# Hand-synchronised two-layer attention kernel: five engine streams over interleaved blocks, a rolled 16-step steady state, and split-precision float32r matmuls

A Trainium2 kernel in raw Bass, reviewed for correctness before it was run.

## The reference

~~~python
import numpy as np
import jax
import jax.numpy as jnp
def _softmax(x, axis=-1):
    return jax.nn.softmax(x, axis=axis)
def _gelu(x):
    return jax.nn.gelu(x, approximate=True)
def _silu(x):
    return jax.nn.silu(x)
def _sigmoid(x):
    return jax.nn.sigmoid(x)
def _layernorm(x, axis=-1, eps=1e-05):
    m = jnp.mean(x, axis=axis, keepdims=True)
    v = jnp.var(x, axis=axis, keepdims=True)
    return (x - m) / jnp.sqrt(v + eps)
def _scatter_add(tgt, idx, src, axis=0):
    return tgt.at[idx].add(src)
def _segment_sum(src, seg, n):
    return jax.ops.segment_sum(src, seg, n)
kernel_name = 'mk_conv_seq_d2_conv_nchw256_r2_a24d8c'
def setup_inputs(seed: int=0):
    np.random.seed(seed)
    _w = jnp.asarray
    def _rec_inputs():
        import jax
        import jax.numpy as jnp
        _gk = jax.random.key(seed)
        x = 7.22e-05 + 1 * jax.random.normal(jax.random.fold_in(_gk, 1), (8, 128, 32, 32), jnp.float32)
        return x
    x = _rec_inputs()
    def _L0_conv_setup():
        import jax, jax.numpy as jnp
        import numpy as np
        C = 128
        def _conv1x1(x, w, b):
            return jnp.einsum('oc,bchw->bohw', w, x) + b[None, :, None, None]
        key = jax.random.key(seed)
        ks = jax.random.split(key, 10)
        scale = 1.0 / np.sqrt(C)
        inp = {'x': jax.random.normal(ks[0], (8, C, 32, 32), dtype=jnp.float32), 'theta_w': jax.random.uniform(ks[1], (C, C), jnp.float32, -scale, scale), 'theta_b': jax.random.uniform(ks[2], (C,), jnp.float32, -scale, scale), 'phi_w': jax.random.uniform(ks[3], (C, C), jnp.float32, -scale, scale), 'phi_b': jax.random.uniform(ks[4], (C,), jnp.float32, -scale, scale), 'g_w': jax.random.uniform(ks[5], (C, C), jnp.float32, -scale, scale), 'g_b': jax.random.uniform(ks[6], (C,), jnp.float32, -scale, scale), 'wz_w': jax.random.uniform(ks[7], (C, C), jnp.float32, -scale, scale), 'wz_b': jax.random.uniform(ks[8], (C,), jnp.float32, -scale, scale), 'w': jnp.float32(0.5)}
        return inp
    _L0_conv_all = _L0_conv_setup()
    _L0_conv_in = {k: v for k, v in _L0_conv_all.items() if k in ('theta_w', 'theta_b', 'phi_w', 'phi_b', 'g_w', 'g_b', 'wz_w', 'wz_b', 'w')}
    del _L0_conv_all
    def _L1_conv_setup():
        import jax, jax.numpy as jnp
        import numpy as np
        B, C, H, W = (4, 128, 32, 32)
        CK = C // 8
        key = jax.random.key(seed)
        ks = jax.random.split(key, 9)
        s = 0.02
        return {'x': jax.random.normal(ks[0], (B, C, H, W), dtype=jnp.float32), 'Wq': jax.random.normal(ks[1], (CK, C), dtype=jnp.float32) * s, 'bq': jnp.zeros((CK,), dtype=jnp.float32), 'Wk': jax.random.normal(ks[2], (CK, C), dtype=jnp.float32) * s, 'bk': jnp.zeros((CK,), dtype=jnp.float32), 'Wv': jax.random.normal(ks[3], (C, C), dtype=jnp.float32) * s, 'bv': jnp.zeros((C,), dtype=jnp.float32), 'gamma': jnp.asarray(0.01, dtype=jnp.float32), 'Wf': jax.random.normal(ks[4], (C, 2 * C), dtype=jnp.float32) * s, 'bf': jnp.zeros((C,), dtype=jnp.float32)}
    _L1_conv_all = _L1_conv_setup()
    _L1_conv_in = {k: v for k, v in _L1_conv_all.items() if k in ('Wq', 'bq', 'Wk', 'bk', 'Wv', 'bv', 'gamma', 'Wf', 'bf')}
    del _L1_conv_all
    return {'x': x, 'L0_conv_theta_w': _L0_conv_in['theta_w'], 'L0_conv_theta_b': _L0_conv_in['theta_b'], 'L0_conv_phi_w': _L0_conv_in['phi_w'], 'L0_conv_phi_b': _L0_conv_in['phi_b'], 'L0_conv_g_w': _L0_conv_in['g_w'], 'L0_conv_g_b': _L0_conv_in['g_b'], 'L0_conv_wz_w': _L0_conv_in['wz_w'], 'L0_conv_wz_b': _L0_conv_in['wz_b'], 'L0_conv_w': _L0_conv_in['w'], 'L1_conv_Wq': _L1_conv_in['Wq'], 'L1_conv_bq': _L1_conv_in['bq'], 'L1_conv_Wk': _L1_conv_in['Wk'], 'L1_conv_bk': _L1_conv_in['bk'], 'L1_conv_Wv': _L1_conv_in['Wv'], 'L1_conv_bv': _L1_conv_in['bv'], 'L1_conv_gamma': _L1_conv_in['gamma'], 'L1_conv_Wf': _L1_conv_in['Wf'], 'L1_conv_bf': _L1_conv_in['bf']}
def reference(x, L0_conv_theta_w, L0_conv_theta_b, L0_conv_phi_w, L0_conv_phi_b, L0_conv_g_w, L0_conv_g_b, L0_conv_wz_w, L0_conv_wz_b, L0_conv_w, L1_conv_Wq, L1_conv_bq, L1_conv_Wk, L1_conv_bk, L1_conv_Wv, L1_conv_bv, L1_conv_gamma, L1_conv_Wf, L1_conv_bf):
    import jax
    import jax.numpy as jnp
    def _L0_conv_ref(x, theta_w, theta_b, phi_w, phi_b, g_w, g_b, wz_w, wz_b, w):
        import jax, jax.numpy as jnp
        import numpy as np
        C = 128
        def _conv1x1(x, w, b):
            return jnp.einsum('oc,bchw->bohw', w, x) + b[None, :, None, None]
        B, Ch, H, W = x.shape
        N = H * W
        theta = _conv1x1(x, theta_w, theta_b).reshape(B, Ch, N)
        phi = _conv1x1(x, phi_w, phi_b).reshape(B, Ch, N)
        g = _conv1x1(x, g_w, g_b).reshape(B, Ch, N)
        scores = jnp.einsum('bcn,bcm->bnm', theta, phi)
        attn = jax.nn.softmax(scores, axis=-1)
        y = jnp.einsum('bnm,bcm->bnc', attn, g)
        y = y.reshape(B, Ch, H, W)
        z = (1.0 - w) * x + w * _conv1x1(y, wz_w, wz_b)
        return z
    def _L1_conv_ref(x, Wq, bq, Wk, bk, Wv, bv, gamma, Wf, bf):
        import jax, jax.numpy as jnp
        import numpy as np
        B, C, H, W = (4, 128, 32, 32)
        CK = C // 8
        b, c, h, w = x.shape
        n = h * w
        xf = x.reshape(b, c, n)
        q = jnp.einsum('oc,bcn->bon', Wq, xf) + bq[None, :, None]
        k = jnp.einsum('oc,bcn->bon', Wk, xf) + bk[None, :, None]
        v = jnp.einsum('oc,bcn->bon', Wv, xf) + bv[None, :, None]
        d_k = q.shape[1]
        att = jnp.einsum('bdi,bdj->bij', q, k) / jnp.sqrt(jnp.asarray(d_k, x.dtype))
        att = jax.nn.softmax(att, axis=-1)
        out = jnp.einsum('bcj,bij->bci', v, att).reshape(b, c, h, w)
        out = gamma * out
        cat = jnp.concatenate([out, x], axis=1)
        fused = jnp.einsum('oc,bchw->bohw', Wf, cat) + bf[None, :, None, None]
        return fused
    def _gn(v, G=32, eps=1e-05):
        B_, C_, H_, W_ = v.shape
        g = v.reshape(B_, G, C_ // G, H_, W_)
        m = jnp.mean(g, axis=(2, 3, 4), keepdims=True)
        s = jnp.var(g, axis=(2, 3, 4), keepdims=True)
        return ((g - m) / jnp.sqrt(s + eps)).reshape(v.shape)
    def _ln_c(v, eps=1e-06):
        m = jnp.mean(v, axis=1, keepdims=True)
        s = jnp.var(v, axis=1, keepdims=True)
        return (v - m) / jnp.sqrt(s + eps)
    def _ln_t(v, eps=1e-05):
        m = jnp.mean(v, axis=-1, keepdims=True)
        s = jnp.var(v, axis=-1, keepdims=True)
        return (v - m) / jnp.sqrt(s + eps)
    def _to_tokens(v):
        B_, C_, H_, W_ = v.shape
        return v.reshape(B_, C_, H_ * W_).transpose(0, 2, 1)
    def _from_tokens(t, like):
        B_, C_, H_, W_ = like.shape
        return t.transpose(0, 2, 1).reshape(B_, C_, H_, W_)
    x = _L0_conv_ref(x, L0_conv_theta_w, L0_conv_theta_b, L0_conv_phi_w, L0_conv_phi_b, L0_conv_g_w, L0_conv_g_b, L0_conv_wz_w, L0_conv_wz_b, L0_conv_w)
    x = _L1_conv_ref(x, L1_conv_Wq, L1_conv_bq, L1_conv_Wk, L1_conv_bk, L1_conv_Wv, L1_conv_bv, L1_conv_gamma, L1_conv_Wf, L1_conv_bf)
    return x
_drawn_inputs = setup_inputs
def setup_inputs(seed=0):
    import zlib
    import numpy as np
    out = dict(_drawn_inputs(seed))
    spreads = {'L1_conv_bq': (0.0, 2.0),
     'L1_conv_bk': (0.0, 2.0),
     'L1_conv_bv': (0.0, 2.0),
     'L1_conv_bf': (0.0, 0.1)}
    factors = {'L0_conv_phi_b': 64.0, 'L1_conv_Wq': 64.0, 'L1_conv_Wk': 64.0, 'L1_conv_Wv': 64.0}
    for name, (base, spread) in spreads.items():
        noise = np.random.default_rng([zlib.crc32(name.encode()), seed]).standard_normal(out[name].shape)
        drawn = base * np.exp(spread * noise) if base else spread * noise
        out[name] = jnp.asarray(drawn.astype(out[name].dtype))
    for name, factor in factors.items():
        out[name] = (out[name] * factor).astype(out[name].dtype)
    return out
~~~

## The kernel

A first version; none has passed the check yet.

The kernel runs a non-local attention layer and a second attention-and-fuse layer for eight batches in one launch. It interleaves half-batch blocks of the two layers so that every engine always has work. Operands are split into high and low float32r parts to recover near-fp32 products. `gamma`, `Wf` and `Wv` are folded into one value projection, and the softmax division is postponed until after the value matmul. A prologue and an epilogue surround a five-trip hardware loop whose semaphore targets advance linearly with `it`.

~~~python
from contextlib import ExitStack
import concourse.bass as bass
from concourse import mybir
B, C, N, CK = 8, 128, 1024, 16
P = 128
HALF = N // 2
TPB = HALF // P
KT = N // P
CPB = 4
ROW = 32
KROWS = 3 * ROW
BLOCKS = []
for _i in range(B + 2):
    if _i < B:
        BLOCKS.append((0, _i, 0))
    if 0 <= _i - 2:
        BLOCKS.append((1, _i - 2, 1))
    if _i < B:
        BLOCKS.append((0, _i, 1))
    if 0 <= _i - 1 < B:
        BLOCKS.append((1, _i - 1, 0))
UNITS = TPB * len(BLOCKS)
PERIOD = 16
LOOP_FROM, LOOP_TRIPS = 20, 5
LOOP_TO = LOOP_FROM + PERIOD * LOOP_TRIPS
LAST_STEP = UNITS + 7
def block_index(layer, b, h):
    return BLOCKS.index((layer, b, h))
def _schedule():
    at = {k: ([], []) for k in range(-1, LAST_STEP)}
    def put(k, when, *groups):
        at[k][when].extend(groups)
    put(-1, 0, ("theta", 0, 0), ("theta", 0, 1), ("phi", 0, 0), ("phi", 0, 1), ("setup", 0, 0))
    put(0, 0, ("g", 0, 0))
    put(1, 0, ("g", 0, 1))
    put(7, 1, ("theta", 1, 0), ("theta", 1, 1), ("phi", 1, 0), ("phi", 1, 1))
    put(10, 1, ("y", 0, 0))
    put(12, 0, ("z", 0, 0))
    put(13, 1, ("g", 1, 0), ("g", 1, 1))
    put(14, 1, ("y", 0, 1))
    put(15, 1, ("z", 0, 1), ("k", 0, 0), ("k", 0, 1), ("q", 0, 0))
    put(16, 0, ("theta", 2, 0), ("q", 0, 1))
    put(17, 0, ("theta", 2, 1), ("f", 0, 0))
    put(18, 0, ("phi", 2, 0), ("v", 0, 0))
    put(19, 0, ("phi", 2, 1), ("v", 0, 1), ("f", 0, 1))
    for i in range(2, B):
        k = LOOP_FROM + PERIOD * (i - 2)
        put(k, 0, ("y", i - 1, 0))
        put(k + 1, 1, ("z", i - 1, 0))
        put(k + 2, 0, ("g", i, 0))
        put(k + 3, 0, ("y", i - 1, 1), ("g", i, 1))
        put(k + 4, 1, ("z", i - 1, 1))
        put(k + 5, 0, ("r", i - 2, 0))
        put(k + 7, 1, ("k", i - 1, 0))
        put(k + 8, 0, ("k", i - 1, 1), ("q", i - 1, 0))
        put(k + 9, 0, ("f", i - 1, 0))
        put(k + 10, 0, ("q", i - 1, 1))
        if i + 1 < B:
            put(k + 11, 1, ("theta", i + 1, 0))
            put(k + 12, 0, ("theta", i + 1, 1), ("phi", i + 1, 0))
            put(k + 13, 0, ("phi", i + 1, 1))
        put(k + 13, 1, ("r", i - 2, 1))
        put(k + 14, 0, ("v", i - 1, 0))
        put(k + 15, 0, ("v", i - 1, 1), ("f", i - 1, 1))
    t = LOOP_FROM + PERIOD * (B - 2)
    put(t, 0, ("y", B - 1, 0))
    put(t + 1, 1, ("z", B - 1, 0))
    put(t + 2, 1, ("y", B - 1, 1))
    put(t + 3, 1, ("z", B - 1, 1), ("k", B - 1, 0), ("k", B - 1, 1), ("q", B - 1, 0))
    put(t + 4, 0, ("q", B - 1, 1))
    put(t + 5, 0, ("r", B - 2, 0))
    put(t + 7, 0, ("f", B - 1, 0))
    put(t + 8, 0, ("r", B - 2, 1))
    put(t + 9, 1, ("v", B - 1, 0), ("v", B - 1, 1))
    put(t + 11, 0, ("f", B - 1, 1))
    put(t + 12, 0, ("r", B - 1, 0))
    put(t + 16, 0, ("r", B - 1, 1))
    return at
SCHEDULE = _schedule()
ORDER = {}
for _k in range(-1, LAST_STEP):
    for _g in SCHEDULE[_k][0] + SCHEDULE[_k][1]:
        ORDER[_g] = len(ORDER)
GROUPS_PER_PERIOD = sum(len(SCHEDULE[k][0] + SCHEDULE[k][1]) for k in range(LOOP_FROM, LOOP_FROM + PERIOD))
SPLIT_X = {-1: 0, 2: 1, 14: 2, **{LOOP_FROM + PERIOD * (i - 2) + 9: i + 1 for i in range(2, B - 1)}}
KEEP_X = {-1: 0, 2: 1, **{LOOP_FROM + PERIOD * (i - 2) + 6: i for i in range(2, B)}}
LOAD_X = {-1: 0, 0: 1, 3: 2, **{LOOP_FROM + PERIOD * (i - 2) + 7: i + 1 for i in range(2, B - 1)}}
W_THETA, W_PHI, W_G, W_Z, W_F2, W_F1, W_V, W_Q = range(0, 8 * P, P)
W_K = W_Q + CK
W_COLS = 7 * P + 2 * CK
SPLIT_COLS = 5 * P
def build(nc, x, weights_t, columns, qk_bias, g_bias, gates, out):
    f32, f32r = mybir.dt.float32, mybir.dt.float32r
    ALU, ACT, AX = mybir.AluOpType, mybir.ActivationFunctionType, mybir.AxisListType
    with ExitStack() as ctx:
        def sb(name, shape, dt=f32):
            return ctx.enter_context(nc.sbuf_tensor(name, shape, dt))
        def sem(name):
            return ctx.enter_context(nc.semaphore(name))
        w_all = sb("w_all", [P, W_COLS])
        w_hi = sb("w_hi", [P, SPLIT_COLS], f32r)
        w_lo = sb("w_lo", [P, SPLIT_COLS], f32r)
        wqk = sb("wqk", [P, 2, 3, ROW])
        wqk_hi = sb("wqk_hi", [P, 2, KROWS], f32r)
        wqk_lo = sb("wqk_lo", [P, 2, KROWS], f32r)
        wv = sb("wv", [P, P])
        wv_hi = sb("wv_hi", [P, P], f32r)
        wv_lo = sb("wv_lo", [P, P], f32r)
        v_bias = sb("v_bias", [P, P])
        g_bias_rows = sb("g_bias_rows", [P, P])
        bv_cols = sb("bv_cols", [P, P])
        col = sb("col", [P, 5])
        qk_b = sb("qk_b", [P, 2])
        gate = sb("gate", [P, 2])
        keep = sb("keep", [P, 2])
        ident = sb("ident", [P, P])
        ones = sb("ones", [P, P])
        ones_r = sb("ones_r", [P, P], f32r)
        warm = sb("warm", [P, 1])
        x_raw = sb("x_raw", [P, N])
        x_hi = sb("x_hi", [P, N], f32r)
        x_lo = sb("x_lo", [P, N], f32r)
        x_keep_0 = sb("x_keep_0", [P, N])
        x_keep = sb("x_keep", [P, N])
        theta_hi = sb("theta_hi", [P, N], f32r)
        theta_lo = sb("theta_lo", [P, N], f32r)
        phi_hi = sb("phi_hi", [P, N], f32r)
        phi_lo = sb("phi_lo", [P, N], f32r)
        g_full = sb("g_full", [P, HALF])
        g_hi = sb("g_hi", [P, N], f32r)
        g_lo = sb("g_lo", [P, N], f32r)
        v_full = sb("v_full", [P, HALF])
        v_hi = sb("v_hi", [P, N], f32r)
        v_lo = sb("v_lo", [P, N], f32r)
        q_op = sb("q_op", [KROWS, N], f32r)
        k_op = sb("k_op", [KROWS, N], f32r)
        probs = sb("probs", [P, 2, N])
        pt_hi = sb("pt_hi", [P, 2, KT, HALF], f32r)
        pt_lo = sb("pt_lo", [P, 2, KT, HALF], f32r)
        neg_max = sb("neg_max", [P, 4])
        row_sum = sb("row_sum", [P, 4, TPB])
        r_inv = sb("r_inv", [P, 4, TPB])
        r_hi = sb("r_hi", [P, TPB], f32r)
        r_lo = sb("r_lo", [P, TPB])
        diag_hi = sb("diag_hi", [P, HALF], f32r)
        diag_lo = sb("diag_lo", [P, HALF], f32r)
        r_rows = sb("r_rows", [P, HALF])
        ut = sb("ut", [P, 2, HALF])
        y_full = sb("y_full", [P, HALF])
        y_hi = sb("y_hi", [P, HALF], f32r)
        y_lo = sb("y_lo", [P, HALF], f32r)
        z_full = sb("z_full", [P, HALF])
        z_hi = sb("z_hi", [P, N], f32r)
        z_lo = sb("z_lo", [P, N], f32r)
        f_part = sb("f_part", [P, N])
        o_sb = sb("o_sb", [P, N])
        scores = ctx.enter_context(nc.psum_tensor("scores", [P, 2, N], f32))
        trans = ctx.enter_context(nc.psum_tensor("trans", [P, N], f32))
        accum = ctx.enter_context(nc.psum_tensor("accum", [P, HALF], f32))
        misc = ctx.enter_context(nc.psum_tensor("misc", [P, HALF], f32))
        weights_loaded = sem("weights_loaded")
        small_loaded = sem("small_loaded")
        x_loaded = sem("x_loaded")
        ident_ready = sem("ident_ready")
        consts_ready = sem("consts_ready")
        w_split = sem("w_split")
        wqk_made = sem("wqk_made")
        wqk_split = sem("wqk_split")
        setup_done = sem("setup_done")
        wv_split = sem("wv_split")
        x_split = sem("x_split")
        x_kept = sem("x_kept")
        scores_ready = sem("scores_ready")
        max_ready = sem("max_ready")
        probs_ready = sem("probs_ready")
        trans_ready = sem("trans_ready")
        pt_hi_ready = sem("pt_hi_ready")
        pt_lo_ready = sem("pt_lo_ready")
        pv_done = sem("pv_done")
        accum_drained = sem("accum_drained")
        r_inv_ready = sem("r_inv_ready")
        misc_ready = sem("misc_ready")
        misc_drained = sem("misc_drained")
        op_hi_ready = sem("op_hi_ready")
        r_split = sem("r_split")
        keep_made = sem("keep_made")
        diag_ready = sem("diag_ready")
        g_split = sem("g_split")
        v_split = sem("v_split")
        y_split = sem("y_split")
        z_split = sem("z_split")
        out_ready = sem("out_ready")
        stored = [sem("stored_0"), sem("stored_1")]
        def units(k, it):
            return k + 1 + PERIOD * it
        def banks(k, bank, it):
            return 2 * k + bank + 1 + 2 * PERIOD * it
        def blocks(gb, it):
            return gb + 1 + (PERIOD // TPB) * it
        def chunks(gb, c, it):
            return CPB * gb + c + 1 + PERIOD * it
        def groups(group, it):
            return ORDER[group] + 1 + GROUPS_PER_PERIOD * it
        def halves(b, h, it, each=1):
            return each * (2 * b + h + 1) + 2 * each * it
        def ops(kind, b, h, it):
            kinds = ("theta", "phi", "q", "k")
            before = [g for g in ORDER if g[0] in kinds and ORDER[g] <= ORDER[(kind, b, h)]]
            return len(before) + 8 * it
        def out_count(gb, it):
            return sum(1 for n in range(gb + 1) if BLOCKS[n][0] == 1) + 2 * it
        def cols(h):
            return slice(h * HALF, (h + 1) * HALF)
        def f(ap):
            return ap.bitcast(f32)
        def steps(engine, emit):
            for k in range(-1, LOOP_FROM):
                emit(k, 0)
            with engine.Fori(0, LOOP_TRIPS) as it:
                for k in range(LOOP_FROM, LOOP_FROM + PERIOD):
                    emit(k, it)
            for k in range(LOOP_TO, LAST_STEP):
                emit(k, 0)
        def drained_block(k):
            gb, off = divmod(k - 10, TPB)
            return gb if off == 0 and 0 <= gb < len(BLOCKS) else None
        def summed_block(k):
            gb, off = divmod(k - 5, TPB)
            return gb if off == 0 and 0 <= gb < len(BLOCKS) else None
        block = ctx.enter_context(nc.Block())
        @block.sync
        def _(sp):
            sp.dma_start(x_raw[:, :], x[0]).then_inc(x_loaded, 16)
            sp.dma_start(col[:, :], columns).then_inc(small_loaded, 16)
            sp.dma_start(qk_b[:, :], qk_bias).then_inc(small_loaded, 16)
            sp.dma_start(gate[:, :], gates.partition_broadcast(P)).then_inc(small_loaded, 16)
            sp.dma_start(g_bias_rows[:, :], g_bias.partition_broadcast(P)).then_inc(small_loaded, 16)
            def emit(k, it):
                if k in LOAD_X and k >= 0:
                    b = LOAD_X[k]
                    sp.wait_ge(x_split, 2 * b + 2 * it)
                    sp.wait_ge(x_kept, b + it)
                    sp.dma_start(x_raw[:, :], x[b + it]).then_inc(x_loaded, 16)
                gb = drained_block(k)
                if gb is not None and BLOCKS[gb][0] == 1:
                    _, b, h = BLOCKS[gb]
                    sp.wait_ge(out_ready, out_count(gb, it))
                    sp.dma_start(out[b + it, :, cols(h)], o_sb[:, cols(h)]).then_inc(stored[h], 16)
            steps(sp, emit)
            for h in range(2):
                sp.wait_ge(stored[h], 16 * B)
        @block.tensor
        def _(pe):
            def three(dst, hi_l, lo_l, hi_r, lo_r):
                nc.tensor.matmul(dst, hi_l, hi_r, start=True, stop=False)
                nc.tensor.matmul(dst, hi_l, lo_r, start=False, stop=False)
                return nc.tensor.matmul(dst, lo_l, hi_r, start=False, stop=True)
            def unit_scores(k, it):
                layer, b, h = BLOCKS[k // TPB]
                t = k % TPB
                if k >= 2:
                    pe.wait_ge(probs_ready, units(k - 2, it))
                if t == 0 and layer == 0:
                    pe.wait_ge(misc_drained, groups(("phi", b, 1), it))
                if t == 0 and layer == 1:
                    pe.wait_ge(misc_drained, groups(("q", b, 0) if h == 0 else ("q", b, 1), it))
                for half in range(2):
                    dst = scores[:, k % 2, cols(half)]
                    if layer == 0:
                        queries = slice(TPB * h + t, N, KT)
                        last = three(dst, theta_hi[:, queries], theta_lo[:, queries],
                                     phi_hi[:, cols(half)], phi_lo[:, cols(half)])
                    else:
                        q0 = h * HALF + t * P
                        last = nc.tensor.matmul(dst, q_op[:, q0:q0 + P], k_op[:, cols(half)], start=True, stop=True)
                last.then_inc(scores_ready, 1)
            def unit_transposes(k, it):
                pe.wait_ge(probs_ready, units(k, it))
                for bank in range(2):
                    if k >= 1:
                        pe.wait_ge(pt_lo_ready, banks(k - 1, bank, it))
                    for n in range(4 * bank, 4 * bank + 4):
                        last = nc.tensor.transpose(trans[:, n * P:(n + 1) * P], probs[:, k % 2, n * P:(n + 1) * P],
                                                   ident[:, :])
                    last.then_inc(trans_ready, 1)
            def value_chunk(gb, c, it):
                layer, b, h = BLOCKS[gb]
                hi, lo = (g_hi, g_lo) if layer == 0 else (v_hi, v_lo)
                if c == 0:
                    pe.wait_ge(pt_lo_ready, banks(TPB * gb + TPB - 1, 1, it))
                    pe.wait_ge(g_split if layer == 0 else v_split, halves(b, 1, it, 2))
                    if gb:
                        pe.wait_ge(accum_drained, blocks(gb - 1, it))
                for n in range(2 * c, 2 * c + 2):
                    tile = slice(n * P, (n + 1) * P)
                    p_hi, p_lo = pt_hi[:, gb % 2, n, :], pt_lo[:, gb % 2, n, :]
                    nc.tensor.matmul(accum[:, :], hi[:, tile], p_hi, start=(n == 0), stop=False)
                    nc.tensor.matmul(accum[:, :], hi[:, tile], p_lo, start=False, stop=False)
                    last = nc.tensor.matmul(accum[:, :], lo[:, tile], p_hi, start=False, stop=(n == KT - 1))
                last.then_inc(pv_done, 1)
            def small(group, it):
                kind, b, h = group
                if ORDER[group]:
                    pe.wait_ge(misc_drained, ORDER[group] + GROUPS_PER_PERIOD * it)
                if kind in ("theta", "phi"):
                    w0 = W_THETA if kind == "theta" else W_PHI
                    pe.wait_ge(x_split, 2 * (b + 1) + 2 * it)
                    last = three(misc[:, :], w_hi[:, w0:w0 + P], w_lo[:, w0:w0 + P], x_hi[:, cols(h)], x_lo[:, cols(h)])
                elif kind in ("g", "v"):
                    if kind == "g":
                        pe.wait_ge(x_split, 2 * (b + 1) + 2 * it)
                        m_hi, m_lo, r_h, r_l = x_hi, x_lo, w_hi[:, W_G:W_G + P], w_lo[:, W_G:W_G + P]
                    else:
                        pe.wait_ge(z_split, halves(b, h, it, 2))
                        m_hi, m_lo, r_h, r_l = z_hi, z_lo, wv_hi[:, :], wv_lo[:, :]
                    for n in range(4):
                        tile = slice(h * HALF + n * P, h * HALF + (n + 1) * P)
                        last = three(misc[:, n * P:(n + 1) * P], m_hi[:, tile], m_lo[:, tile], r_h, r_l)
                elif kind == "y":
                    pe.wait_ge(accum_drained, blocks(block_index(0, b, h), it))
                    for n in range(4):
                        last = nc.tensor.transpose(misc[:, n * P:(n + 1) * P], ut[:, h, n * P:(n + 1) * P], ident[:, :])
                elif kind == "z":
                    pe.wait_ge(y_split, halves(b, h, it, 2))
                    last = three(misc[:, :], w_hi[:, W_Z:W_Z + P], w_lo[:, W_Z:W_Z + P], y_hi[:, :], y_lo[:, :])
                elif kind in ("q", "k"):
                    i = 0 if kind == "q" else 1
                    pe.wait_ge(z_split, halves(b, h, it, 2))
                    last = three(misc[0:KROWS, :], wqk_hi[:, i, :], wqk_lo[:, i, :], z_hi[:, cols(h)], z_lo[:, cols(h)])
                elif kind == "f":
                    last = three(misc[:, :], w_hi[:, W_F2:W_F2 + P], w_lo[:, W_F2:W_F2 + P],
                                 z_hi[:, cols(h)], z_lo[:, cols(h)])
                elif kind == "r":
                    pe.wait_ge(diag_ready, 2 * out_count(block_index(1, b, h), it))
                    nc.tensor.matmul(misc[:, :], ones_r[:, :], diag_hi[:, :], start=True, stop=False)
                    last = nc.tensor.matmul(misc[:, :], ones_r[:, :], diag_lo[:, :], start=False, stop=True)
                else:
                    pe.wait_ge(consts_ready, 4)
                    nc.tensor.matmul(misc[:, 0:P], w_all[:, W_V:W_V + P], w_all[:, W_F1:W_F1 + P], start=True, stop=True)
                    last = nc.tensor.matmul(misc[:, P:2 * P], bv_cols[:, :], w_all[:, W_F1:W_F1 + P],
                                            start=True, stop=True)
                last.then_inc(misc_ready, 1)
            pe.wait_ge(w_split, 2)
            def emit(k, it):
                if 0 <= k < UNITS:
                    unit_scores(k, it)
                if k == 0:
                    pe.wait_ge(w_split, 4)
                    pe.wait_ge(ident_ready, 2)
                if k == 15:
                    pe.wait_ge(wqk_split, 2)
                if k == 18:
                    pe.wait_ge(wv_split, 2)
                before, after = SCHEDULE[k]
                for group in before:
                    small(group, it)
                gb, c = divmod(k - 6, CPB)
                if 0 <= gb < len(BLOCKS):
                    value_chunk(gb, c, it)
                for group in after:
                    small(group, it)
                if 0 <= k - 1 < UNITS:
                    unit_transposes(k - 1, it)
            steps(pe, emit)
        @block.scalar
        def _(act):
            act.dma_start(w_all[:, 0:2 * P], weights_t[:, 0:2 * P]).then_inc(weights_loaded, 16)
            act.dma_start(w_all[:, 2 * P:W_COLS], weights_t[:, 2 * P:W_COLS]).then_inc(weights_loaded, 16)
            act.wait_ge(consts_ready, 1)
            nc.scalar.activation(warm[:, :], ones[:, 0:1], ACT.Exp)
            act.wait_ge(small_loaded, 64)
            def unit_exp(k, it):
                gb, t = divmod(k, TPB)
                act.wait_ge(max_ready, units(k, it))
                if k >= 2:
                    act.wait_ge(trans_ready, banks(k - 2, 1, it))
                if t == 0 and gb >= 4:
                    act.wait_ge(r_inv_ready, blocks(gb - 4, it))
                nc.scalar.activation(probs[:, k % 2, :], scores[:, k % 2, :], ACT.Exp, bias=neg_max[:, k % 4:k % 4 + 1],
                                     accum_out=row_sum[:, gb % 4, t:t + 1]).then_inc(probs_ready, 1)
            def unit_hi(k, it):
                gb, t = divmod(k, TPB)
                for bank in range(2):
                    act.wait_ge(trans_ready, banks(k, bank, it))
                    if t == 0 and bank == 0 and gb >= 2:
                        act.wait_ge(pv_done, chunks(gb - 2, CPB - 1, it))
                    nc.scalar.activation(pt_hi[:, gb % 2, 4 * bank:4 * bank + 4, t * P:(t + 1) * P],
                                         trans[:, cols(bank)].rearrange("p (n q) -> p n q", n=4),
                                         ACT.Copy).then_inc(pt_hi_ready, 1)
            def small(group, it):
                kind, b, h = group
                if kind not in ("theta", "phi", "q", "k", "f", "r"):
                    return
                act.wait_ge(misc_ready, groups(group, it))
                if kind in ("theta", "phi"):
                    dst, c = (theta_hi, 0) if kind == "theta" else (phi_hi, 1)
                    nc.scalar.activation(dst[:, cols(h)], misc[:, :], ACT.Identity,
                                         bias=col[:, c:c + 1]).then_inc(op_hi_ready, 1)
                elif kind in ("q", "k"):
                    dst, c = (q_op, 0) if kind == "q" else (k_op, 1)
                    nc.scalar.activation(dst[:, cols(h)], misc[0:KROWS, :], ACT.Identity,
                                         bias=qk_b[0:KROWS, c:c + 1]).then_inc(op_hi_ready, 1)
                elif kind == "f":
                    if b > 0:
                        act.wait_ge(out_ready, out_count(block_index(1, b - 1, h), it))
                    nc.scalar.activation(f_part[:, cols(h)], misc[:, :], ACT.Identity,
                                         bias=col[:, 4:5]).then_inc(misc_drained, 1)
                else:
                    n = out_count(block_index(1, b, h), 0)
                    if n > 1:
                        prev = [g for g, (layer, _, _) in enumerate(BLOCKS) if layer == 1][n - 2]
                        act.wait_ge(accum_drained, blocks(prev, it))
                    nc.scalar.activation(r_rows[:, :], misc[:, :], ACT.Copy).then_inc(misc_drained, 1)
            def emit(k, it):
                gb = drained_block(k)
                if gb is not None and BLOCKS[gb][0] == 0:
                    _, b, h = BLOCKS[gb]
                    act.wait_ge(pv_done, chunks(gb, CPB - 1, it))
                    if b > 0:
                        act.wait_ge(misc_ready, groups(("y", b - 1, h), it))
                    nc.scalar.activation(ut[:, h, :], accum[:, :], ACT.Copy).then_inc(accum_drained, 1)
                if 0 <= k - 2 < UNITS:
                    unit_hi(k - 2, it)
                if 0 <= k - 1 < UNITS:
                    unit_exp(k - 1, it)
                for group in SCHEDULE[k][0] + SCHEDULE[k][1]:
                    small(group, it)
            steps(act, emit)
        @block.vector
        def _(dve):
            nc.vector.memset(ones[:, :], 1.0).then_inc(consts_ready, 1)
            nc.vector.memset(ones_r[:, :].bitcast(f32), 1.0).then_inc(consts_ready, 1)
            nc.vector.memset(wqk[:, :, :, :], 0.0).then_inc(wqk_made, 1)
            dve.wait_ge(weights_loaded, 16)
            nc.vector.tensor_copy(w_hi[:, 0:2 * P], w_all[:, 0:2 * P]).then_inc(w_split, 1)
            dve.wait_ge(w_split, 1)
            nc.vector.tensor_tensor(w_lo[:, 0:2 * P], w_all[:, 0:2 * P], f(w_hi[:, 0:2 * P]),
                                    ALU.subtract).then_inc(w_split, 1)
            dve.wait_ge(small_loaded, 64)
            def late_setup():
                rest = slice(2 * P, SPLIT_COLS)
                dve.wait_ge(weights_loaded, 32)
                nc.vector.tensor_copy(w_hi[:, rest], w_all[:, rest]).then_inc(w_split, 1)
                dve.wait_ge(w_split, 3)
                nc.vector.tensor_tensor(w_lo[:, rest], w_all[:, rest], f(w_hi[:, rest]),
                                        ALU.subtract).then_inc(w_split, 1)
                dve.wait_ge(consts_ready, 2)
                nc.vector.tensor_scalar(bv_cols[:, :], ones[:, :], col[:, 3:4], None, ALU.mult).then_inc(consts_ready, 1)
                nc.vector.tensor_scalar(qk_b[:, 0:1], qk_b[:, 0:1], CK ** -0.5, None, ALU.mult).then_inc(consts_ready, 1)
                dve.wait_ge(wqk_made, 1)
                for i, (w0, scale) in enumerate(((W_Q, CK ** -0.5), (W_K, 1.0))):
                    for n in range(3):
                        nc.vector.tensor_scalar(wqk[:, i, n, 0:CK], w_all[:, w0:w0 + CK], scale, None,
                                                ALU.mult).then_inc(wqk_made, 1)
                dve.wait_ge(wqk_made, 7)
                flat = wqk[:, :, :, :].rearrange("p i n c -> p i (n c)")
                nc.vector.tensor_copy(wqk_hi[:, :, :], flat).then_inc(wqk_split, 1)
                dve.wait_ge(wqk_split, 1)
                nc.vector.tensor_tensor(wqk_lo[:, :, :], flat, f(wqk_hi[:, :, :]), ALU.subtract).then_inc(wqk_split, 1)
            def unit_max(k, it):
                dve.wait_ge(scores_ready, units(k, it))
                if k >= 4:
                    dve.wait_ge(probs_ready, units(k - 4, it))
                nc.vector.tensor_reduce(neg_max[:, k % 4:k % 4 + 1], scores[:, k % 2, :], AX.X, ALU.max,
                                        negate=True).then_inc(max_ready, 1)
            def unit_lo(k, it):
                gb, t = divmod(k, TPB)
                for bank in range(2):
                    dve.wait_ge(pt_hi_ready, banks(k, bank, it))
                    if t == 0 and bank == 0 and gb >= 2:
                        dve.wait_ge(pv_done, chunks(gb - 2, CPB - 1, it))
                    at = (slice(None), gb % 2, slice(4 * bank, 4 * bank + 4), slice(t * P, (t + 1) * P))
                    nc.vector.tensor_tensor(pt_lo[at], trans[:, cols(bank)].rearrange("p (n q) -> p n q", n=4),
                                            f(pt_hi[at]), ALU.subtract).then_inc(pt_lo_ready, 1)
            def small(group, it):
                kind, b, h = group
                if kind in ("f", "r"):
                    return
                if kind in ("theta", "phi", "q", "k"):
                    dve.wait_ge(op_hi_ready, ops(kind, b, h, it))
                    if kind in ("theta", "phi"):
                        (hi, lo), c = ((theta_hi, theta_lo), 0) if kind == "theta" else ((phi_hi, phi_lo), 1)
                        nc.vector.scalar_tensor_tensor(lo[:, cols(h)], misc[:, :], col[:, c:c + 1], f(hi[:, cols(h)]),
                                                       ALU.add, ALU.subtract).then_inc(misc_drained, 1)
                    else:
                        dst, c, r0 = (q_op, 0, ROW) if kind == "q" else (k_op, 1, 2 * ROW)
                        rows = slice(r0, r0 + ROW)
                        nc.vector.scalar_tensor_tensor(dst[rows, cols(h)], misc[rows, :], qk_b[rows, c:c + 1],
                                                       f(dst[rows, cols(h)]), ALU.add,
                                                       ALU.subtract).then_inc(misc_drained, 1)
                    return
                dve.wait_ge(misc_ready, groups(group, it))
                four = misc[:, :].rearrange("p (n c) -> p n c", n=4)
                if kind in ("g", "v"):
                    full, bias, split = (g_full, g_bias_rows, g_split) if kind == "g" else (v_full, v_bias, v_split)
                    if 2 * b + h:
                        dve.wait_ge(split, halves(b, h, it, 2) - 2)
                    if kind == "v" and (b, h) == (0, 0):
                        dve.wait_ge(setup_done, 1)
                    nc.vector.tensor_tensor(full[:, :].rearrange("p (n c) -> p n c", n=4), four,
                                            bias[:, :].unsqueeze(1).broadcast_to([P, 4, P]),
                                            ALU.add).then_inc(misc_drained, 1)
                elif kind == "y":
                    if 2 * b + h:
                        dve.wait_ge(y_split, halves(b, h, it, 2) - 2)
                    gb = block_index(0, b, h)
                    dve.wait_ge(r_inv_ready, blocks(gb, it))
                    nc.vector.tensor_tensor(y_full[:, :].rearrange("p (n c) -> p n c", n=4), four,
                                            r_inv[:, gb % 4, :].unsqueeze(2).broadcast_to([P, 4, P]),
                                            ALU.mult).then_inc(misc_drained, 1)
                elif kind == "z":
                    if 2 * b + h:
                        dve.wait_ge(z_split, halves(b, h, it, 2) - 2)
                    dve.wait_ge(x_kept, b + 1 + it)
                    keep_of = x_keep_0 if b == 0 else x_keep
                    nc.vector.scalar_tensor_tensor(z_full[:, :], misc[:, :], gate[:, 0:1], keep_of[:, cols(h)],
                                                   ALU.mult, ALU.add).then_inc(misc_drained, 1)
                else:
                    nc.vector.tensor_scalar(v_bias[:, :], misc[:, P:2 * P], gate[:, 1:2], None,
                                            ALU.mult).then_inc(setup_done, 1)
                    nc.vector.tensor_scalar(wv[:, :], misc[:, 0:P], gate[:, 1:2], None,
                                            ALU.mult).then_inc(misc_drained, 1)
                    dve.wait_ge(misc_drained, groups(group, it))
                    nc.vector.tensor_copy(wv_hi[:, :], wv[:, :]).then_inc(wv_split, 1)
                    dve.wait_ge(wv_split, 1)
                    nc.vector.tensor_tensor(wv_lo[:, :], wv[:, :], f(wv_hi[:, :]), ALU.subtract).then_inc(wv_split, 1)
            def emit(k, it):
                gb = drained_block(k)
                if gb is not None and BLOCKS[gb][0] == 1:
                    _, b, h = BLOCKS[gb]
                    dve.wait_ge(pv_done, chunks(gb, CPB - 1, it))
                    dve.wait_ge(misc_drained, groups(("r", b, h), it))
                    if b > 0:
                        dve.wait_ge(stored[h], 16 * b + 16 * it)
                    nc.vector.tensor_tensor(o_sb[:, cols(h)], accum[:, :], r_rows[:, :],
                                            ALU.mult).then_inc(accum_drained, 1)
                gb = summed_block(k)
                if gb is not None:
                    dve.wait_ge(probs_ready, units(TPB * gb + TPB - 1, it))
                    if gb >= 4:
                        layer, b, h = BLOCKS[gb - 4]
                        if layer == 0:
                            dve.wait_ge(misc_drained, groups(("y", b, h), it))
                        else:
                            dve.wait_ge(diag_ready, 2 * out_count(gb - 4, it))
                    nc.vector.reciprocal(r_inv[:, gb % 4, :], row_sum[:, gb % 4, :]).then_inc(r_inv_ready, 1)
                if 0 <= k - 2 < UNITS:
                    unit_lo(k - 2, it)
                for n, group in enumerate(SCHEDULE[k][0]):
                    if group[0] == "setup":
                        late_setup()
                    small(group, it)
                if 0 <= k < UNITS:
                    unit_max(k, it)
                for group in SCHEDULE[k][1]:
                    small(group, it)
            steps(dve, emit)
        @block.gpsimd
        def _(pool):
            nc.gpsimd.memset(ident[:, :], 0.0).then_inc(ident_ready, 1)
            pool.wait_ge(small_loaded, 64)
            def split_x(b, it):
                pool.wait_ge(x_loaded, 16 * (b + 1) + 16 * it)
                if b > 0:
                    pool.wait_ge(misc_ready, groups(("g", b - 1, 1), it))
                nc.gpsimd.tensor_copy(x_hi[:, :], x_raw[:, :]).then_inc(x_split, 1)
                pool.wait_ge(x_split, 2 * b + 1 + 2 * it)
                nc.gpsimd.tensor_tensor(x_lo[:, :], x_raw[:, :], f(x_hi[:, :]), ALU.subtract).then_inc(x_split, 1)
            def keep_x(b, it):
                pool.wait_ge(x_loaded, 16 * (b + 1) + 16 * it)
                if b >= 2:
                    pool.wait_ge(misc_drained, groups(("z", b - 1, 1), it))
                dst = x_keep_0 if b == 0 else x_keep
                nc.gpsimd.tensor_scalar(dst[:, :], x_raw[:, :], keep[:, 0:1], keep[:, 1:2],
                                        ALU.mult, ALU.add).then_inc(x_kept, 1)
            def parts(full, hi, lo, done, count):
                nc.gpsimd.tensor_copy(hi, full).then_inc(done, 1)
                pool.wait_ge(done, count - 1)
                nc.gpsimd.tensor_tensor(lo, full, f(hi), ALU.subtract).then_inc(done, 1)
            def small(group, it):
                kind, b, h = group
                if kind not in ("g", "v", "y", "z"):
                    return
                pool.wait_ge(misc_drained, groups(group, it))
                if kind == "g":
                    if b > 0:
                        pool.wait_ge(pv_done, chunks(block_index(0, b - 1, 1), CPB - 1, it))
                    parts(g_full[:, :], g_hi[:, cols(h)], g_lo[:, cols(h)], g_split, halves(b, h, it, 2))
                elif kind == "v":
                    if b > 0:
                        pool.wait_ge(pv_done, chunks(block_index(1, b - 1, 1), CPB - 1, it))
                    parts(v_full[:, :], v_hi[:, cols(h)], v_lo[:, cols(h)], v_split, halves(b, h, it, 2))
                elif kind == "y":
                    if 2 * b + h:
                        last = ("z", b, 0) if h else ("z", b - 1, 1)
                        pool.wait_ge(misc_ready, groups(last, it))
                    parts(y_full[:, :], y_hi[:, :], y_lo[:, :], y_split, halves(b, h, it, 2))
                else:
                    if b > 0:
                        pool.wait_ge(misc_ready, groups(("f", b - 1, 1), it))
                    parts(z_full[:, :], z_hi[:, cols(h)], z_lo[:, cols(h)], z_split, halves(b, h, it, 2))
            def emit(k, it):
                if k in KEEP_X and k >= 0:
                    keep_x(KEEP_X[k], it)
                if k in SPLIT_X:
                    split_x(SPLIT_X[k], it)
                if k == -1:
                    pool.wait_ge(ident_ready, 1)
                    nc.gpsimd.affine_select(out=ident[:, :], in_=ident[:, :], compare_op=ALU.not_equal, fill=1.0, base=0,
                                            pattern=[[-1, P]], channel_multiplier=1).then_inc(ident_ready, 1)
                    nc.gpsimd.tensor_scalar(keep[:, 0:1], gate[:, 0:1], -1.0, 1.0, ALU.mult, ALU.add).then_inc(keep_made, 1)
                    nc.gpsimd.tensor_tensor(keep[:, 1:2], gate[:, 0:1], col[:, 2:3], ALU.mult).then_inc(keep_made, 1)
                    pool.wait_ge(keep_made, 2)
                    keep_x(0, it)
                gb = summed_block(k - 1)
                if gb is not None and BLOCKS[gb][0] == 1:
                    _, b, h = BLOCKS[gb]
                    n = out_count(gb, 0)
                    pool.wait_ge(r_inv_ready, blocks(gb, it))
                    if n > 1:
                        lb = [g for g, (layer, _, _) in enumerate(BLOCKS) if layer == 1][n - 2]
                        pool.wait_ge(misc_ready, groups(("r",) + BLOCKS[lb][1:], it))
                        pool.wait_ge(diag_ready, 2 * (n - 1) + 4 * it)
                    nc.gpsimd.tensor_copy(r_hi[:, :], r_inv[:, gb % 4, :]).then_inc(r_split, 1)
                    pool.wait_ge(r_split, 2 * n - 1 + 4 * it)
                    nc.gpsimd.tensor_tensor(r_lo[:, :], r_inv[:, gb % 4, :], f(r_hi[:, :]), ALU.subtract).then_inc(r_split, 1)
                    pool.wait_ge(r_split, 2 * n + 4 * it)
                    eye = ident[:, :].unsqueeze(1).broadcast_to([P, TPB, P])
                    for diag, r in ((diag_hi, f(r_hi[:, :])), (diag_lo, r_lo[:, :])):
                        nc.gpsimd.tensor_tensor(diag[:, :].rearrange("p (n q) -> p n q", n=TPB), eye,
                                                r.unsqueeze(2).broadcast_to([P, TPB, P]), ALU.mult).then_inc(diag_ready, 1)
                for group in SCHEDULE[k][0] + SCHEDULE[k][1]:
                    small(group, it)
                gb = drained_block(k)
                if gb is not None and BLOCKS[gb][0] == 1:
                    _, b, h = BLOCKS[gb]
                    pool.wait_ge(accum_drained, blocks(gb, it))
                    pool.wait_ge(misc_drained, groups(("f", b, h), it))
                    nc.gpsimd.tensor_tensor(o_sb[:, cols(h)], o_sb[:, cols(h)], f_part[:, cols(h)],
                                            ALU.add).then_inc(out_ready, 1)
            steps(pool, emit)
def kernel(x, L0_conv_theta_w, L0_conv_theta_b, L0_conv_phi_w, L0_conv_phi_b, L0_conv_g_w, L0_conv_g_b,
           L0_conv_wz_w, L0_conv_wz_b, L0_conv_w, L1_conv_Wq, L1_conv_bq, L1_conv_Wk, L1_conv_bk, L1_conv_Wv,
           L1_conv_bv, L1_conv_gamma, L1_conv_Wf, L1_conv_bf):
    import numpy as np
    import concourse.bacc as bacc
    from concourse.bass_utils import run_bass_kernel_spmd
    def a(v):
        return np.asarray(v)
    f1, f2 = a(L1_conv_Wf)[:, :C], a(L1_conv_Wf)[:, C:]
    qk = np.zeros((P, 2), np.float32)
    for n in range(3):
        qk[ROW * n:ROW * n + CK, 0] = a(L1_conv_bq)
        qk[ROW * n:ROW * n + CK, 1] = a(L1_conv_bk)
    arrays = {
        "x": np.ascontiguousarray(a(x).reshape(B, C, N)),
        "weights_t": np.ascontiguousarray(np.concatenate(
            [a(L0_conv_theta_w).T, a(L0_conv_phi_w).T, a(L0_conv_g_w).T, a(L0_conv_wz_w).T, f2.T, f1.T,
             a(L1_conv_Wv), a(L1_conv_Wq).T, a(L1_conv_Wk).T], axis=1)),
        "columns": np.ascontiguousarray(np.stack(
            [a(L0_conv_theta_b), a(L0_conv_phi_b), a(L0_conv_wz_b), a(L1_conv_bv), a(L1_conv_bf)], axis=1)),
        "qk_bias": qk,
        "g_bias": np.ascontiguousarray(a(L0_conv_g_b)),
        "gates": np.stack([a(L0_conv_w), a(L1_conv_gamma)]),
    }
    nc = bacc.Bacc("TRN2", target_bir_lowering=False, num_devices=1)
    args = [nc.dram_tensor(f"{name}_dram", v.shape, mybir.dt.from_np(v.dtype), kind="ExternalInput").ap()
            for name, v in arrays.items()]
    out = nc.dram_tensor("out_dram", (B, C, N), mybir.dt.float32, kind="ExternalOutput").ap()
    build(nc, *args, out)
    r = run_bass_kernel_spmd(nc, [{f"{name}_dram": v for name, v in arrays.items()}], core_ids=[0])
    return r.results[0]["out_dram"].reshape(B, C, 32, 32)
~~~

## The check

The check is the build for the chip, then a run in the instruction-level simulator with its race detector on. The run must end, and the outputs must be finite and agree with the reference within bounds. The ways it can end:

A. it passes
B. a data race: two accesses to the same memory (SBUF, PSUM or DRAM) that nothing orders, a PSUM bank conflict among them
C. a semaphore race: a wait that different increments can meet, or an increment or clear that is not ordered with a wait and can change what the wait sees
D. deadlock or hang: instructions wait on each other for ever, whether the build finds the cycle, the simulator stops, or the run times out
E. NaN or inf turns up in an output or on the way
F. wrong values: finite, but they differ from the reference by more than the check allows
G. a read of memory that was never written or still holds another tile's data, or an access out of bounds
H. the build refuses the kernel: no space, an operand or instruction that the hardware rules do not allow, or a check of the builder such as low-precision accumulation
I. the chip stops the program with an error

## The review, before the run

**Space and layout, safe.** PSUM is 4 + 2 + 1 + 1 banks, all eight. SBUF is about 186 KiB per partition, which fits. Queries `slice(TPB*h + t, N, KT)` give n = 8p + 4h + t, which matches the reference's untransposed reshape of y. The folded `wv`, the three 32-row q/k groups and the diagonal broadcast of 1/rowsum check out algebraically.

**PSUM, safe.**
- `scores`: PE waits `probs_ready` of unit k-2, which follows the max.
- `trans`: ACT reads, then DVE after `pt_hi_ready`, then PE after `pt_lo_ready`, bank by bank.
- `accum` and `misc`: drained by ACT or DVE, but PE waits for each drain before the next group, so increments from two engines cannot swap.

**Operand reuse, safe.** `theta`/`phi` of the next batch and `k` are issued after the last score unit that reads the old ones (steps 7, 16, 31, 27, 119). `pt_hi`, `g_hi`, `v_hi`, `z_hi`, `ut`, `x_hi` and `x_keep` each have a wait that covers reuse. `diag_*` and `r_rows` lose their static `n > 1` wait on later trips. They stay ordered through `r_inv_ready`, because DVE has already waited for the previous `r`.

**Deadlock.** A period has 20 groups (orders 29 to 48). Targets taken from prologue groups are off by a few. For example `("phi",2,1)` gives 47 where 45 would do on trip 1. Every such group has been issued by then, so these only over-wait. No cycle found.

**Startup weights, least trusted.** ACT issues two DMAs back to back: `w_all[:, 0:2 * P]` and `w_all[:, 2 * P:W_COLS]`, both `.then_inc(weights_loaded, 16)`. DVE then does `dve.wait_ge(weights_loaded, 16)` and reads the first slice. Nothing orders the two completions, and the total is 32. Sixteen can therefore be reached by the second transfer, or by a mixture of both. The Trainium skill's "DMA: Bandwidth & Descriptors" says that completion is not FIFO per issuing engine and that two in-flight DMAs on one semaphore can satisfy a wait early. `small_loaded` avoids this by waiting for all 64. `x_loaded` has one load in flight. `stored` has one semaphore per half. Only `weights_loaded` is waited on at a partial count, and this is the first wait that matters in the run.

**Output buffer in the loop.** DVE guards `o_sb` with `if b > 0: dve.wait_ge(stored[h], 16 * b + 16 * it)`. The layer-1 blocks drained inside the loop are gb 4 and 6, `(1,0,0)` and `(1,0,1)`. There `b` is the Python constant 0 on all five trips, so the wait is never emitted. On trip 1 DVE overwrites `o_sb[:, cols(h)]` with no completion wait on trip 0's store. Only FIFO behaviour of the SP queue, through the later x load, would order them. This is a second race if DMAs are treated as independent.

**Reciprocal slot in the loop.** `y` uses `r_inv[:, gb % 4, :]` with `gb = block_index(0, b, h)`. At loop step 20 the group is `("y", 1, 0)`, whose gb is 2, so the slot is 2. On trip 1 the real block is `(0,2,0)` at gb 5, slot 1, because the first periods are shorter: (0,1,0) to (0,2,0) advances 3 blocks, not 4. Slot 2 then holds the reciprocal of gb 6, a layer-1 block. Batches 2 to 5, half 0, are scaled by the wrong row sums. Layer-1 softmax is nearly one-hot (sum near 1) while layer-0 sums are several, so the result is finite and plainly wrong. It would show only in the final comparison.

**Build.** `ones_r` is set through an f32 bitcast and read as float32r. This is a small legality doubt.

The order of discovery decides the letter. The shared DMA semaphore comes at startup, the `o_sb` race on trip 1, and the wrong slot at the end. If the detector takes one queue's DMAs as FIFO, both early faults vanish and the wrong values remain.

A 1%, B 18%, C 44%, D 3%, E 1%, F 26%, G 2%, H 4%, I 1%

Forecast: C.

## The result

The version failed with a semaphore race.

~~~text
SemaphoreRace: DVE (I-3084) waits for semaphore $100 weights_loaded >= 16, which can be met by Activation (I-2313) (incremented it to 16) and also by Activation (I-2314) (incremented it to 32): on hardware the wait may pass after either.
~~~

## The repair

A later version passed the same check. Against the failing version:

~~~diff
--- before.py
+++ after.py
@@ -116,6 +116,7 @@
         ident = sb("ident", [P, P])
         ones = sb("ones", [P, P])
         ones_r = sb("ones_r", [P, P], f32r)
+        zero = sb("zero", [P, 1])
         warm = sb("warm", [P, 1])
         x_raw = sb("x_raw", [P, N])
         x_hi = sb("x_hi", [P, N], f32r)
@@ -159,10 +160,12 @@
         accum = ctx.enter_context(nc.psum_tensor("accum", [P, HALF], f32))
         misc = ctx.enter_context(nc.psum_tensor("misc", [P, HALF], f32))
         weights_loaded = sem("weights_loaded")
+        rest_loaded = sem("rest_loaded")
         small_loaded = sem("small_loaded")
         x_loaded = sem("x_loaded")
         ident_ready = sem("ident_ready")
         consts_ready = sem("consts_ready")
+        zero_ready = sem("zero_ready")
         w_split = sem("w_split")
         wqk_made = sem("wqk_made")
         wqk_split = sem("wqk_split")
@@ -221,6 +224,12 @@
                     emit(k, it)
             for k in range(LOOP_TO, LAST_STEP):
                 emit(k, 0)
+        def slot(gb):
+            layer, _, h = BLOCKS[gb]
+            return 2 * layer + h
+        def last_of_slot(gb):
+            layer, b, h = BLOCKS[gb]
+            return block_index(layer, b - 1, h) if b else gb - PERIOD // TPB
         def drained_block(k):
             gb, off = divmod(k - 10, TPB)
             return gb if off == 0 and 0 <= gb < len(BLOCKS) else None
@@ -238,7 +247,6 @@
             def emit(k, it):
                 if k in LOAD_X and k >= 0:
                     b = LOAD_X[k]
-                    sp.wait_ge(x_split, 2 * b + 2 * it)
                     sp.wait_ge(x_kept, b + it)
                     sp.dma_start(x_raw[:, :], x[b + it]).then_inc(x_loaded, 16)
                 gb = drained_block(k)
@@ -365,7 +373,7 @@
         @block.scalar
         def _(act):
             act.dma_start(w_all[:, 0:2 * P], weights_t[:, 0:2 * P]).then_inc(weights_loaded, 16)
-            act.dma_start(w_all[:, 2 * P:W_COLS], weights_t[:, 2 * P:W_COLS]).then_inc(weights_loaded, 16)
+            act.dma_start(w_all[:, 2 * P:W_COLS], weights_t[:, 2 * P:W_COLS]).then_inc(rest_loaded, 16)
             act.wait_ge(consts_ready, 1)
             nc.scalar.activation(warm[:, :], ones[:, 0:1], ACT.Exp)
             act.wait_ge(small_loaded, 64)
@@ -374,10 +382,10 @@
                 act.wait_ge(max_ready, units(k, it))
                 if k >= 2:
                     act.wait_ge(trans_ready, banks(k - 2, 1, it))
-                if t == 0 and gb >= 4:
-                    act.wait_ge(r_inv_ready, blocks(gb - 4, it))
+                if t == 0 and gb >= 5:
+                    act.wait_ge(r_inv_ready, blocks(last_of_slot(gb), it))
                 nc.scalar.activation(probs[:, k % 2, :], scores[:, k % 2, :], ACT.Exp, bias=neg_max[:, k % 4:k % 4 + 1],
-                                     accum_out=row_sum[:, gb % 4, t:t + 1]).then_inc(probs_ready, 1)
+                                     accum_out=row_sum[:, slot(gb), t:t + 1]).then_inc(probs_ready, 1)
             def unit_hi(k, it):
                 gb, t = divmod(k, TPB)
                 for bank in range(2):
@@ -406,11 +414,14 @@
                     nc.scalar.activation(f_part[:, cols(h)], misc[:, :], ACT.Identity,
                                          bias=col[:, 4:5]).then_inc(misc_drained, 1)
                 else:
-                    n = out_count(block_index(1, b, h), 0)
-                    if n > 1:
-                        prev = [g for g, (layer, _, _) in enumerate(BLOCKS) if layer == 1][n - 2]
-                        act.wait_ge(accum_drained, blocks(prev, it))
                     nc.scalar.activation(r_rows[:, :], misc[:, :], ACT.Copy).then_inc(misc_drained, 1)
+            def keep_x(b, it):
+                act.wait_ge(x_split, 2 * b + 2 + 2 * it)
+                if b >= 2:
+                    act.wait_ge(misc_drained, groups(("z", b - 1, 1), it))
+                dst = x_keep_0 if b == 0 else x_keep
+                nc.scalar.activation(dst[:, :], x_raw[:, :], ACT.Identity, scale=keep[:, 0:1],
+                                     bias=keep[:, 1:2]).then_inc(x_kept, 1)
             def emit(k, it):
                 gb = drained_block(k)
                 if gb is not None and BLOCKS[gb][0] == 0:
@@ -425,6 +436,10 @@
                     unit_exp(k - 1, it)
                 for group in SCHEDULE[k][0] + SCHEDULE[k][1]:
                     small(group, it)
+                if k in KEEP_X:
+                    if k < 0:
+                        act.wait_ge(keep_made, 2)
+                    keep_x(KEEP_X[k], it)
             steps(act, emit)
         @block.vector
         def _(dve):
@@ -439,7 +454,7 @@
             dve.wait_ge(small_loaded, 64)
             def late_setup():
                 rest = slice(2 * P, SPLIT_COLS)
-                dve.wait_ge(weights_loaded, 32)
+                dve.wait_ge(rest_loaded, 16)
                 nc.vector.tensor_copy(w_hi[:, rest], w_all[:, rest]).then_inc(w_split, 1)
                 dve.wait_ge(w_split, 3)
                 nc.vector.tensor_tensor(w_lo[:, rest], w_all[:, rest], f(w_hi[:, rest]),
@@ -506,7 +521,7 @@
                     gb = block_index(0, b, h)
                     dve.wait_ge(r_inv_ready, blocks(gb, it))
                     nc.vector.tensor_tensor(y_full[:, :].rearrange("p (n c) -> p n c", n=4), four,
-                                            r_inv[:, gb % 4, :].unsqueeze(2).broadcast_to([P, 4, P]),
+                                            r_inv[:, slot(gb), :].unsqueeze(2).broadcast_to([P, 4, P]),
                                             ALU.mult).then_inc(misc_drained, 1)
                 elif kind == "z":
                     if 2 * b + h:
@@ -537,13 +552,7 @@
                 gb = summed_block(k)
                 if gb is not None:
                     dve.wait_ge(probs_ready, units(TPB * gb + TPB - 1, it))
-                    if gb >= 4:
-                        layer, b, h = BLOCKS[gb - 4]
-                        if layer == 0:
-                            dve.wait_ge(misc_drained, groups(("y", b, h), it))
-                        else:
-                            dve.wait_ge(diag_ready, 2 * out_count(gb - 4, it))
-                    nc.vector.reciprocal(r_inv[:, gb % 4, :], row_sum[:, gb % 4, :]).then_inc(r_inv_ready, 1)
+                    nc.vector.reciprocal(r_inv[:, slot(gb), :], row_sum[:, slot(gb), :]).then_inc(r_inv_ready, 1)
                 if 0 <= k - 2 < UNITS:
                     unit_lo(k - 2, it)
                 for n, group in enumerate(SCHEDULE[k][0]):
@@ -557,24 +566,21 @@
             steps(dve, emit)
         @block.gpsimd
         def _(pool):
+            nc.gpsimd.memset(zero[:, :], 0.0).then_inc(zero_ready, 1)
             nc.gpsimd.memset(ident[:, :], 0.0).then_inc(ident_ready, 1)
+            pool.wait_ge(zero_ready, 1)
             pool.wait_ge(small_loaded, 64)
+            def round_to(hi, full):
+                return nc.gpsimd.tensor_tensor(hi, full, zero[:, :].broadcast_to([P, full.shape[1]]), ALU.add)
             def split_x(b, it):
                 pool.wait_ge(x_loaded, 16 * (b + 1) + 16 * it)
                 if b > 0:
                     pool.wait_ge(misc_ready, groups(("g", b - 1, 1), it))
-                nc.gpsimd.tensor_copy(x_hi[:, :], x_raw[:, :]).then_inc(x_split, 1)
+                round_to(x_hi[:, :], x_raw[:, :]).then_inc(x_split, 1)
                 pool.wait_ge(x_split, 2 * b + 1 + 2 * it)
                 nc.gpsimd.tensor_tensor(x_lo[:, :], x_raw[:, :], f(x_hi[:, :]), ALU.subtract).then_inc(x_split, 1)
-            def keep_x(b, it):
-                pool.wait_ge(x_loaded, 16 * (b + 1) + 16 * it)
-                if b >= 2:
-                    pool.wait_ge(misc_drained, groups(("z", b - 1, 1), it))
-                dst = x_keep_0 if b == 0 else x_keep
-                nc.gpsimd.tensor_scalar(dst[:, :], x_raw[:, :], keep[:, 0:1], keep[:, 1:2],
-                                        ALU.mult, ALU.add).then_inc(x_kept, 1)
             def parts(full, hi, lo, done, count):
-                nc.gpsimd.tensor_copy(hi, full).then_inc(done, 1)
+                round_to(hi, full).then_inc(done, 1)
                 pool.wait_ge(done, count - 1)
                 nc.gpsimd.tensor_tensor(lo, full, f(hi), ALU.subtract).then_inc(done, 1)
             def small(group, it):
@@ -600,8 +606,6 @@
                         pool.wait_ge(misc_ready, groups(("f", b - 1, 1), it))
                     parts(z_full[:, :], z_hi[:, cols(h)], z_lo[:, cols(h)], z_split, halves(b, h, it, 2))
             def emit(k, it):
-                if k in KEEP_X and k >= 0:
-                    keep_x(KEEP_X[k], it)
                 if k in SPLIT_X:
                     split_x(SPLIT_X[k], it)
                 if k == -1:
@@ -610,20 +614,17 @@
                                             pattern=[[-1, P]], channel_multiplier=1).then_inc(ident_ready, 1)
                     nc.gpsimd.tensor_scalar(keep[:, 0:1], gate[:, 0:1], -1.0, 1.0, ALU.mult, ALU.add).then_inc(keep_made, 1)
                     nc.gpsimd.tensor_tensor(keep[:, 1:2], gate[:, 0:1], col[:, 2:3], ALU.mult).then_inc(keep_made, 1)
-                    pool.wait_ge(keep_made, 2)
-                    keep_x(0, it)
                 gb = summed_block(k - 1)
                 if gb is not None and BLOCKS[gb][0] == 1:
                     _, b, h = BLOCKS[gb]
                     n = out_count(gb, 0)
                     pool.wait_ge(r_inv_ready, blocks(gb, it))
-                    if n > 1:
-                        lb = [g for g, (layer, _, _) in enumerate(BLOCKS) if layer == 1][n - 2]
-                        pool.wait_ge(misc_ready, groups(("r",) + BLOCKS[lb][1:], it))
-                        pool.wait_ge(diag_ready, 2 * (n - 1) + 4 * it)
-                    nc.gpsimd.tensor_copy(r_hi[:, :], r_inv[:, gb % 4, :]).then_inc(r_split, 1)
+                    if n > 1 or not isinstance(it, int):
+                        last = ORDER["r", b, 0] if h else ORDER["r", b - 1, 1] if b else ORDER["r", b, 1] - GROUPS_PER_PERIOD
+                        pool.wait_ge(misc_ready, last + 1 + GROUPS_PER_PERIOD * it)
+                    round_to(r_hi[:, :], r_inv[:, slot(gb), :]).then_inc(r_split, 1)
                     pool.wait_ge(r_split, 2 * n - 1 + 4 * it)
-                    nc.gpsimd.tensor_tensor(r_lo[:, :], r_inv[:, gb % 4, :], f(r_hi[:, :]), ALU.subtract).then_inc(r_split, 1)
+                    nc.gpsimd.tensor_tensor(r_lo[:, :], r_inv[:, slot(gb), :], f(r_hi[:, :]), ALU.subtract).then_inc(r_split, 1)
                     pool.wait_ge(r_split, 2 * n + 4 * it)
                     eye = ident[:, :].unsqueeze(1).broadcast_to([P, TPB, P])
                     for diag, r in ((diag_hi, f(r_hi[:, :])), (diag_lo, r_lo[:, :])):
~~~

## Which parts matter

Each of these was run through the same check:

- only the part of the repair at lines 119 to 162 (from `warm = sb("warm", [P, 1])`) of the failing version: failed with a semaphore race, as before
- only the part of the repair at lines 166 to 241 (from `w_split = sem("w_split")`) of the failing version: failed with a semaphore race, as before
- the repair without its part at lines 428 to 509 (from `steps(act, emit)`) of the failing version: deadlocked ("DeadlockException: Deadlock detected! / simulate(): machine quiescent with 49 timeline(s) still parked — deadlock: /   core 0 I-132: parked on DeviceAcquire { device: Engine { engine: PE, component: WAIT_STAGE }, role: OTHER, parts: DeviceParts { mask: 65535, mode: 0 } }")

## Why

**The fault.** Two DMAs issued back to back by the scalar engine increment one semaphore:

- `act.dma_start(w_all[:, 0:2 * P], weights_t[:, 0:2 * P]).then_inc(weights_loaded, 16)`
- `act.dma_start(w_all[:, 2 * P:W_COLS], weights_t[:, 2 * P:W_COLS]).then_inc(weights_loaded, 16)`

DVE then runs `dve.wait_ge(weights_loaded, 16)` and copies `w_all[:, 0:2 * P]` into `w_hi`. The two loads total 32, the wait asks for 16, and DVE has no other wait for the first load before that copy. Nothing in the code makes the second load wait for the first, so either increment can satisfy the wait. If the second does, the first 256 columns may not have landed.

The tool says this: the wait `>= 16` can be met by I-2313 (to 16) and by I-2314 (to 32), both Activation. Only these two instructions increment `weights_loaded`. The later `dve.wait_ge(weights_loaded, 32)` was sound, because 32 is the full total.

**The cure.** Three lines of the repair belong to it:

- the declaration `rest_loaded = sem("rest_loaded")`;
- the second load's `.then_inc(rest_loaded, 16)`;
- `dve.wait_ge(rest_loaded, 16)` in `late_setup`.

`weights_loaded` then has a single increment of 16, so its wait can only mean the first load. This is a cure, because each load now has its own completion count.

**What the part runs decide.** The part at 119 to 162 holds only the declarations of `zero` and `rest_loaded`, with nothing using `rest_loaded`, and it failed as before. The part at 166 to 241 declares `zero_ready`, adds `slot` and `last_of_slot` and drops one `x_split` wait, and it also failed as before.

The repair without 428 to 509 deadlocked, and two stoppages follow from the code:

- DVE keeps `dve.wait_ge(weights_loaded, 32)` while only 16 can arrive. In DVE's code that wait stands before the two increments that bring `consts_ready` to 4. PE's step -1 setup group has `pe.wait_ge(consts_ready, 4)`. PE therefore waits for DVE, and DVE waits for a count nobody will supply.
- The ACT calls to `keep_x` are missing and the Pool ones are already removed, so nothing increments `x_kept`. At step 0 SP reaches `sp.wait_ge(x_kept, b + it)` with target 1 and parks.

That run does not separate the two stoppages, and it does not tie I-132 to a line.

**Not part of this fault.**

- `keep_x` moved from Pool to ACT, and `round_to` with `zero` replaced Pool's `tensor_copy`.
- The `r_inv` and `row_sum` guards changed, and the waits around `r_rows` and `diag_*` were reworked.
- `slot(gb)` replaced `gb % 4`. By count, `("y", 1, 0)` in the loop bakes in slot 2 (gb 2), while on the second trip the block is (0,2,0) at gb 5, whose reciprocal went to slot 1. That would be a wrong-values fault behind this one. Not run on its own.

**Unsettled.** The three lines alone were not run. They should remove this message, but the slot arithmetic says the outputs would still be wrong. No run shows whether the other changes were needed.

## On a chip

Yes, it could do harm: the Trainium skill's "DMA: Bandwidth & Descriptors" says completion is not FIFO per issuing engine, and that two in-flight DMAs on one semaphore can satisfy an early wait with a mix of their engines' increments, leaving stale partitions (seen on trn2). Here `w_hi` and `w_lo` for theta and phi could then be built from bytes of `w_all` that have not landed, with no error raised. This rests on that page and the code; no chip run is shown.

## The review in hindsight

The review was right. The deciding step was setting the wait against the sum of increments: "the total is 32. Sixteen can therefore be reached by the second transfer, or by a mixture of both." It also contrasted this with `small_loaded`, which is waited on at its full 64, and placed the fault at startup ahead of the other suspicions.

One flaw is real. The review listed the missing in-loop `stored[h]` wait on `o_sb` as a second race if DMAs are treated as independent, and joined the two: "If the detector takes one queue's DMAs as FIFO, both early faults vanish". The two did not stand or fall together. The guard `if b > 0: dve.wait_ge(stored[h], 16 * b + 16 * it)` is unchanged in the version that passed, so this check does not object to it, while it did object to the partial wait. Whether `o_sb` is safe on a chip is not shown.

The slot finding agrees with the repair's `slot(gb)`, but the failing run reported the semaphore race and does not test that finding.

## What to carry to other kernels

For every semaphore that DMAs increment, add up, at each wait, the increments already landed and all those that can be in flight together, and compare the sum with the wait. A wait below that sum does not say which of the transfers in flight has landed, even when one engine issued them in order. Check that a load waited on while another is in flight has its own semaphore, or that the wait is for the full total. When an increment moves to a new semaphore, check every wait that counted it: a target that needed it may no longer be reachable.
